# A change to a kernel

A Trainium2 kernel in Tile for eight cores. Each change is traced through the code before it is run; then its result is given, and at the end why.

## The inputs

From the reference program:

~~~python
kernel_name = 'mk_cond_seq_d2_seqx_r4_830f2a'
~~~

The reference program's inputs, by name, type and shape, before any split over the cores:

~~~text
x: bfloat16 [8, 512, 256]
cond_256: bfloat16 [8, 64]
L0_cond_attn_gamma_w: bfloat16 [256, 64]
L0_cond_attn_beta_w: bfloat16 [256, 64]
L0_cond_W_q: bfloat16 [256, 256]
L0_cond_W_k: bfloat16 [256, 256]
L0_cond_W_v: bfloat16 [256, 256]
L0_cond_W_o: bfloat16 [256, 256]
L0_cond_attn_alpha_w: bfloat16 [256, 64]
L0_cond_ffn_gamma_w: bfloat16 [256, 64]
L0_cond_ffn_beta_w: bfloat16 [256, 64]
L0_cond_gate_w: bfloat16 [1024, 256]
L0_cond_hidden_w: bfloat16 [1024, 256]
L0_cond_out_w: bfloat16 [256, 1024]
L0_cond_out_b: bfloat16 [256]
L0_cond_ffn_alpha_w: bfloat16 [256, 64]
L1_cond_norm_w: bfloat16 [256, 64]
L1_cond_up_w: bfloat16 [2048, 256]
L1_cond_down_w: bfloat16 [256, 1024]
~~~

## The kernel

This version passes the check below.

~~~python
from contextlib import ExitStack
import numpy as np
import concourse.bass as bass
import concourse.tile as tile
from concourse import mybir
from concourse.kernels.custom_comms.operand import get_peer_info
from concourse.libnrt import PhysicalAddress, logical_to_physical_core_id
from concourse.masks import make_identity
BF = mybir.dt.bfloat16
F16 = mybir.dt.float16
F32 = mybir.dt.float32
I32 = mybir.dt.int32
ALU = mybir.AluOpType
ACT = mybir.ActivationFunctionType
AX = mybir.AxisListType
ET = mybir.EngineType
P = 128
D = 256
H = 16
FF = 1024
EPS = 1e-6
SAFE = 60.0
def input_shard_spec():
    b = ("core_a", "core_b", "hbm")
    return {
        "x": (b, None, None), "cond_256": (b, None),
        "L0_cond_gate_w": (b, None), "L0_cond_hidden_w": (b, None), "L1_cond_up_w": (b, None),
        "L0_cond_out_w": (None, b), "L1_cond_down_w": (None, b),
    }
def kernel(tc, ins, outs):
    nc = tc.nc
    out = outs[0]
    PSUM = bass.MemoryType.PSUM
    hm_d = nc.inline_tensor((np.arange(P)[:, None] // 16 == np.arange(8)[None, :]).astype(np.float32))
    with (
        tc.sbuf_pool(name="cst", bufs=1) as cst,
        tc.sbuf_pool(name="wk", bufs=2) as wk,
        ExitStack() as es,
        ExitStack() as ms,
    ):
        ms.enter_context(tc.manual_schedule(engines={ET.PE, ET.Activation, ET.DVE, ET.SP, ET.Pool}))
        ybuf = cst.tile([P, 8, 4, D], BF, name="ybuf")
        gh = cst.tile([P, 8, 2, 2, P], BF, name="gh")
        od = cst.tile([P, 8, 2 * D + 2], BF, name="od")
        uT = cst.tile([P, 8, 2, D], BF, name="uT")
        cc = es.enter_context(tc.collective(replica_groups=[list(range(8))],
                                            shared_outs=[ybuf[:], gh[:], od[:], uT[:]], sems=7))
        ident = cst.tile([P, P], BF, name="ident")
        make_identity(nc, ident[:])
        warm = cst.tile([P, 4], F32, name="warm")
        nc.gpsimd.memset(warm[:], -0.5)
        def load(eng, n, shape, pat, **kw):
            t = cst.tile(shape, BF, name="n_" + n)
            eng.dma_start(t[:], ins[n].rearrange(pat, **kw))
            return t
        x_sb = cst.tile([P, 4, D], BF, name="x_sb")
        nc.sync.dma_start(x_sb[:], ins["x"][0].rearrange("(p q) d -> p q d", p=P))
        cond_names = [
            "L0_cond_attn_gamma_w", "L0_cond_attn_beta_w", "L0_cond_attn_alpha_w",
            "L0_cond_ffn_gamma_w", "L0_cond_ffn_beta_w", "L0_cond_ffn_alpha_w", "L1_cond_norm_w",
        ]
        cw = cst.tile([P, 7, 2, 64], BF, name="cw")
        tb = cst.tile([P, 64], BF, name="tb")
        hm = cst.tile([P, 8], F32, name="hm")
        wn = {}
        for i in range(2):
            nc.scalar.dma_start(cw[:, i], ins[cond_names[i]].rearrange("(c p) t -> p c t", p=P))
        nc.sync.dma_start(tb[:], ins["cond_256"][0:1, :].broadcast_to([P, 64]))
        for n in ("W_k", "W_q", "W_v"):
            wn[n] = load(nc.sync, "L0_cond_" + n, [P, 2, D], "(c p) i -> p c i", p=P)
        nc.gpsimd.dma_start(hm[:], hm_d[:, :])
        gs = load(nc.gpsimd, "L0_cond_gate_w", [P, D], "p i -> p i")
        hs = load(nc.gpsimd, "L0_cond_hidden_w", [P, D], "p i -> p i")
        os_ = load(nc.sync, "L0_cond_out_w", [P, 2, P], "(c p) i -> p c i", p=P)
        ds_ = load(nc.sync, "L1_cond_down_w", [P, 2, P], "(c p) i -> p c i", p=P)
        us = load(nc.sync, "L1_cond_up_w", [P, 2, D], "(c p) i -> p c i", p=P)
        for i in range(2, 7):
            nc.sync.dma_start(cw[:, i], ins[cond_names[i]].rearrange("(c p) t -> p c t", p=P))
        won = load(nc.sync, "L0_cond_W_o", [P, 2, D], "(c p) i -> p c i", p=P)
        outb = load(nc.sync, "L0_cond_out_b", [1, D], "(o d) -> o d", o=1)
        exps = cst.tile([P, 1], F32, name="exps")
        nc.scalar.activation(exps[:], warm[:, 0:1], ACT.Exp)
        ones_f = cst.tile([P, P], F32, name="ones_f")
        nc.vector.memset(ones_f[:], 1.0)
        ones_b = cst.tile([P, P], BF, name="ones_b")
        nc.vector.memset(ones_b[:], 1.0)
        vaug = cst.tile([P, 4, H, 17], BF, name="vaug")
        nc.vector.memset(vaug[:, :, :, 16:17], 1.0)
        wkM = cst.tile([P, 2, 2, D], BF, name="wkM")
        nc.vector.memset(wkM[:], 0.0)
        def rsqrt(dst, ss, n):
            v = wk.tile([P, n], F32, name=f"rs_v{n}")
            nc.gpsimd.tensor_scalar(v[:], ss, 1.0 / D, EPS, ALU.mult, ALU.add)
            nc.gpsimd.tensor_tensor(dst, v[:], warm[:, 0:n], ALU.pow)
        def sumsq_a(acc, src):
            j = wk.tile([P, D], BF, name="sqa")
            nc.scalar.activation(j[:], src, ACT.Square, accum_out=acc)
        def sumsq_v(acc, src):
            j = wk.tile([P, D], BF, name="sqj")
            nc.vector.scalar_tensor_tensor(j[:], src, 1.0, src, ALU.mult, ALU.mult, accum_out=acc)
        ss = cst.tile([P, 4], F32, name="ss1")
        for q in range(2):
            sumsq_v(ss[:, q : q + 1], x_sb[:, q])
        for q in range(2, 4):
            sumsq_a(ss[:, q : q + 1], x_sb[:, q])
        r1 = cst.tile([P, 4], F32, name="r1")
        rsqrt(r1[:], ss[:], 4)
        xn = cst.tile([P, 4, D], BF, name="xn")
        cv = cst.tile([P, 7, 2], F32, name="cv")
        def cond_vec(lo, hi, eng):
            n = 2 * (hi - lo)
            cprod = cst.tile([P, n, 64], F32, name=f"cprod{lo}")
            eng.tensor_tensor(
                cprod[:], cw[:, lo:hi].rearrange("p a c t -> p (a c) t"),
                tb[:].unsqueeze(1).broadcast_to([P, n, 64]), ALU.mult)
            return cprod
        def cond_red(cprod, lo, hi):
            nc.vector.tensor_reduce(cv[:, lo:hi].rearrange("p a c -> p (a c)"), cprod[:], AX.X, ALU.add)
        cond_red(cond_vec(0, 2, nc.vector), 0, 2)
        for q in range(4):
            nc.vector.tensor_scalar(xn[:, q], x_sb[:, q], r1[:, q : q + 1], None, ALU.mult)
        o_nat = cst.tile([P, 4, D], BF, name="o_nat")
        oT = cst.tile([P, 2, 512], BF, name="oT")
        hT = cst.tile([P, 2, 512], BF, name="hT")
        h2T = cst.tile([P, 2, 512], BF, name="h2T")
        h3T = cst.tile([P, 2, 512], BF, name="h3T")
        qT = cst.tile([P, 2, 512], BF, name="qT")
        kM = cst.tile([P, 2, 2, 512], BF, name="kM")
        x2 = cst.tile([P, 4, D], F32, name="x2")
        x3 = cst.tile([P, 4, D], F32, name="x3")
        yo = cst.tile([P, 4, D], BF, name="yo")
        aT = cst.tile([P, 8, 512], BF, name="aT")
        wT = {n: cst.tile([P, 2, D], BF, name="t" + n) for n in ("W_q", "W_k", "W_v")}
        woT = cst.tile([P, 2, D], BF, name="woT")
        wo_s = cst.tile([P, 2, D], BF, name="wo_s")
        dq = cst.tile([P, 8, D], F16, name="dq")
        dT = cst.tile([P, 8, D], BF, name="dT")
        owT = cst.tile([P, 8, D], BF, name="owT")
        arow = cst.tile([P, D], BF, name="arow")
        wm = cst.tile([P, 2], F32, name="wm")
        brow = cst.tile([1, D], BF, name="brow")
        def evac_v(dst, ps):
            nc.vector.tensor_copy(dst, ps)
        def evac_a(dst, ps):
            nc.scalar.copy(dst, ps)
        ident16 = cst.tile([P, P], F16, name="ident16")
        nc.gpsimd.tensor_copy(ident16[:], ident[:])
        def tr_blocks(pool, dst, srcs, evac, idn=None, dt=BF):
            ps = pool.tile([P, 8, P], dt, name="g")
            for i, s in enumerate(srcs):
                nc.tensor.transpose(ps[:, i], s, ident[:] if idn is None else idn)
            evac(dst, ps[:, 0 : len(srcs)])
        def w256(pool, src, dst, evac):
            tr_blocks(pool, dst[:].rearrange("p k (c o) -> p (k c) o", c=2),
                      [src[:, c, k * P : (k + 1) * P] for k in range(2) for c in range(2)], evac)
        def tq(q):
            return bass.ds(q * P, P)
        def td(t, q):
            return t[:].rearrange("p q d -> p (q d)")[:, bass.ds(q * D, D)]
        def tile_oT(pool, q):
            ps = pool.tile([P, 2, P], BF, name="g")
            for c in range(2):
                nc.tensor.transpose(ps[:, c], o_nat[:].rearrange("p q d -> p (q d)")[:, bass.ds(q * D + c * P, P)], ident[:])
            nc.vector.tensor_copy(oT[:, :, tq(q)], ps[:])
        def tile_wo(pool, q):
            ps = pool.tile([P, D], F32, name="g")
            for k in range(2):
                nc.tensor.matmul(ps[:], oT[:, k, tq(q)], woT[:, k], start=k == 0, stop=k == 1)
            nc.vector.tensor_tensor(td(x2, q), ps[:], td(x_sb, q), ALU.add)
        def sums(xin, q, act):
            s1 = wk.tile([P, 1], F32, name="s1q", bufs=4)
            (sumsq_a if act else sumsq_v)(s1[:], td(xin, q))
            return s1
        def rs(s1):
            r = wk.tile([P, 1], F32, name="rq", bufs=4)
            rsqrt(r[:], s1[:], 1)
            return r
        def xnorm(xin, q, r, eng):
            t = wk.tile([P, D], BF, name="xq", bufs=4)
            if eng is nc.scalar:
                nc.scalar.mul(t[:], td(xin, q), r[:])
            else:
                eng.tensor_scalar(t[:], td(xin, q), r[:], 1.0, ALU.mult, ALU.mult)
            return t
        def norm_T(t, dst, q, gi, bi, act):
            ps = psG.tile([P, 2, P], BF, name="g")
            for c in range(2):
                nc.tensor.transpose(ps[:, c], t[:, c * P : (c + 1) * P], ident[:])
            for c in range(2):
                d_ = dst[:, c, tq(q)]
                g_, b_ = cv[:, gi, c : c + 1], cv[:, bi, c : c + 1] if bi is not None else 0.0
                if act:
                    nc.scalar.activation(d_, ps[:, c], ACT.Identity, bias=b_, scale=g_)
                elif bi is None:
                    nc.vector.tensor_scalar(d_, ps[:, c], g_, None, ALU.mult)
                else:
                    nc.vector.tensor_scalar(d_, ps[:, c], g_, b_, ALU.mult, ALU.add)
        def ffn1_mm(pool, name, q, g, off=False):
            t = tq(q)
            ghf = gh[:].rearrange("p r i k o -> p (r i k o)")
            ps = pool.tile([P, 2, 2, P], F32, name=name)
            for i in range(2):
                for f in range(2):
                    for k in range(2):
                        nc.tensor.matmul(ps[:, i, f], ghf[:, bass.ds(g * 1024 + f * 512 + i * 256 + k * P, P)], h2T[:, k, t],
                                         start=k == 0, stop=k == 1)
            th = wk.tile([P, 2, P], F32, name="th")
            nc.scalar.activation(th[:], ps[:, 0], ACT.Tanh, scale=0.5)
            hb = None
            if off:
                hb = wk.tile([P, 2, P], BF, name="hb")
                nc.scalar.copy(hb[:], ps[:, 1])
            return ps, th, hb
        def ffn1_mul(pg, q, g):
            ps, th, hb = pg
            u = wk.tile([P, 2, P], BF, name="u")
            nc.vector.scalar_tensor_tensor(u[:], th[:], 1.0, ps[:, 0], ALU.add, ALU.mult)
            (nc.vector if hb is None else nc.gpsimd).tensor_tensor(
                aT[:, bass.ds(2 * g, 2), tq(q)], u[:], ps[:, 1] if hb is None else hb[:], ALU.mult)
        def ffn1_g(pool, name, q, g, off=False):
            ffn1_mul(ffn1_mm(pool, name, q, g, off), q, g)
        def out_a(pool, q):
            ps = pool.tile([P, D], F32, name="g")
            nc.tensor.matmul(ps[:], ones_b[0:1, :], brow[:], start=True, stop=False)
            for f in range(4):
                nc.tensor.matmul(ps[:], aT[:, f, tq(q)], owT[:, f], start=False, stop=False)
            return ps
        def out_b(ps, q):
            for f in range(4, 8):
                nc.tensor.matmul(ps[:], aT[:, f, tq(q)], owT[:, f], start=False, stop=f == 7)
            nc.vector.tensor_tensor(td(x3, q), ps[:], td(x2, q), ALU.add)
        def ffn1_out(pool, q):
            out_b(out_a(pool, q), q)
        with (
            tc.tile_pool(name="psS", bufs=2, space=PSUM) as psS,
            tc.tile_pool(name="psO", bufs=2, space=PSUM) as psO,
            tc.tile_pool(name="psG", bufs=2, space=PSUM) as psG,
            tc.sbuf_pool(name="pT", bufs=10) as ppT,
        ):
            def heat(n):
                dummy = psO.tile([P, P], F32, name="o")
                for _ in range(n):
                    nc.tensor.matmul(dummy[:], ident[:], ident[:], start=True, stop=True)
            heat(24)
            pw = psS.tile([P, 2, 4, 2, P], BF, name="s")
            for i, w in enumerate((wn["W_k"], wn["W_q"])):
                for k in range(2):
                    for c in range(2):
                        nc.tensor.transpose(pw[:, i, 2 * k + c, 0], w[:, c, k * P : (k + 1) * P], ident[:])
            for e in range(2):
                nc.scalar.copy(wkM[:, e].rearrange("p k (c g e d) -> p (k c) g e d", c=2, g=4, e=2)[:, :, :, e],
                               pw[:, 0, :, 0].rearrange("p a (g e d) -> p a g e d", g=4, e=2)[:, :, :, e])
            pv = psS.tile([P, 2, 4, 2, P], BF, name="s")
            for k in range(2):
                for c in range(2):
                    nc.tensor.transpose(pv[:, 0, 2 * k + c, 0], wn["W_v"][:, c, k * P : (k + 1) * P], ident[:])
            nc.vector.tensor_copy(wT["W_v"][:].rearrange("p k (c o) -> p (k c) o", c=2), pv[:, 0, :, 0])
            nc.scalar.copy(wT["W_q"][:].rearrange("p k (c o) -> p (k c) o", c=2), pw[:, 1, :, 0])
            gh_m = cst.tile([P, 4, P], BF, name="gh_m")
            od_m = cst.tile([P, 2 * D + 2], BF, name="od_m")
            up_m = cst.tile([P, 4, P], BF, name="up_m")
            def send(i, dst, src):
                inc = cc.remote_dma_broadcast_einops(dst, src, remote_sem=cc.sems[4 + i], repeat="R p f -> S p R f")
                cc.wait_inc(cc.sems[4 + i], inc, acquire=[dst])
            tr_blocks(psG, gh_m[:], [w[:, k * P : (k + 1) * P] for w in (gs, hs) for k in range(2)], evac_a)
            send(0, gh[:].rearrange("p r i k o -> p r (i k o)"), gh_m[:].rearrange("p a o -> p (a o)"))
            dsum = cst.tile([P, 1], F32, name="dsum")
            nc.vector.tensor_reduce(dsum[:], ds_[:], AX.XY, ALU.add, apply_absolute_value=True)
            nc.vector.tensor_copy(od_m[:, 2 * D : 2 * D + 1], dsum[:])
            nc.vector.tensor_tensor(od_m[:, 2 * D + 1 :], dsum[:], od_m[:, 2 * D : 2 * D + 1], ALU.subtract)
            tr_blocks(psG, od_m[:, 0 : 2 * D].rearrange("p (a o) -> p a o", a=4), [w[:, c] for w in (os_, ds_) for c in range(2)], evac_a)
            send(1, od[:], od_m[:])
            ph = [psS.tile([P, 4, P], BF, name="s"), psO.tile([P, 4, P], BF, name="o")]
            for c in range(2):
                for q in range(4):
                    nc.tensor.transpose(ph[c][:, q], xn[:, q, c * P : (c + 1) * P], ident[:])
            hT4 = hT[:].rearrange("p c (q t) -> p c q t", q=4)
            nc.scalar.activation(hT4[:, 0], ph[0][:], ACT.Identity, bias=cv[:, 1, 0:1], scale=cv[:, 0, 0:1])
            nc.vector.tensor_scalar(hT4[:, 1], ph[1][:], cv[:, 0, 1:2], cv[:, 1, 1:2], ALU.mult, ALU.add)
            heat(13)
            def q_proj(ps, c, t0, n):
                t = slice(t0, t0 + n)
                for k in range(2):
                    nc.tensor.matmul(ps, wT["W_q"][:, k, c * P : (c + 1) * P], hT[:, k, t], start=k == 0, stop=k == 1)
                nc.vector.tensor_copy(qT[:, c, t], ps)
            def k_mm(ps, c, e, t0, n):
                for k in range(2):
                    nc.tensor.matmul(ps, wkM[:, e, k, c * P : (c + 1) * P], hT[:, k, t0 : t0 + n], start=k == 0, stop=k == 1)
            def k_proj(c, e):
                ps = psG.tile([P, 512], F32, name="g")
                k_mm(ps[:], c, e, 0, 512)
                nc.vector.tensor_copy(kM[:, e, c], ps[:])
            def q_g(c, t0, n):
                q_proj(psG.tile([P, n], F32, name="g")[:], c, t0, n)
            def v_proj(g):
                ps = psG.tile([P, 2, D], F32, name="g")
                for i in range(2):
                    for k in range(2):
                        nc.tensor.matmul(ps[:, i], hT[:, k, (2 * g + i) * P : (2 * g + i + 1) * P], wT["W_v"][:, k],
                                         start=k == 0, stop=k == 1)
                nc.vector.tensor_copy(vaug[:, 2 * g : 2 * g + 2, :, 0:16], ps[:].rearrange("p a (h d) -> p a h d", h=H))
            k0 = [psG.tile([P, 256], F32, name="g") for _ in range(2)]
            for e in range(2):
                k_mm(k0[e][:], 0, e, 0, 256)
            nc.vector.tensor_copy(kM[:, 0, 0, 0:256], k0[0][:])
            nc.scalar.copy(kM[:, 1, 0, 0:256], k0[1][:])
            q_proj(psO.tile([P, P], F32, name="o")[:], 0, 0, P)
            k1 = psO.tile([P, 2, 256], F32, name="o")
            for e in range(2):
                k_mm(k1[:, e], 0, e, 256, 256)
            nc.vector.tensor_copy(kM[:, :, 0, 256:512], k1[:])
            def S_step(q, c, j0, kp):
                s = psS.tile([P, 2, 2, 2, P], F32, name="s")
                for e in range(2):
                    for kc in range(2):
                        for i in range(2):
                            r = 32 * (j0 + i)
                            k0_ = (2 * kp + kc) * P
                            nc.tensor.matmul(s[:, i, e, kc], kM[r : r + 32, e, c, k0_ : k0_ + P],
                                             qT[r : r + 32, c, q * P : (q + 1) * P], start=True, stop=True)
                pt = ppT.tile([P, 2, 2, 2, P], BF, name="pt")
                nc.scalar.activation(pt[:], s[:], ACT.Exp, scale=0.25)
                return pt
            def new_o():
                hold["o"] = psO.tile([P, 512], F32, name="o")
                hold["open"] = False
            def AV_half(q, c, j0, pts, kp):
                hold["open"] = kp == 0
                o = hold["o"][:, 0:68].rearrange("p (h d) -> p h d", h=4)
                n = 8 * kp
                for i in range(2):
                    for e in range(2):
                        for kc in range(2):
                            nc.tensor.matmul(o[:, 2 * i + e], pts[kp][:, i, e, kc],
                                             vaug[:, 2 * kp + kc, 8 * c + 2 * (j0 + i) + e], start=n == 0, stop=n == 15)
                            n += 1
                if kp == 0:
                    return
                h0 = 8 * c + 2 * j0
                rec = wk.tile([P, 4, 1], F32, name="rec")
                nc.vector.reciprocal(rec[:], o[:, :, 16:17])
                dst = o_nat[:, q, h0 * 16 : h0 * 16 + 64].rearrange("p (h d) -> p h d", h=4)
                nc.vector.tensor_tensor(dst, o[:, :, 0:16], rec[:].broadcast_to([P, 4, 16]), ALU.mult)
            def AV(st):
                AV_half(*st, 0)
                AV_half(*st, 1)
            wsum = cst.tile([P, 1], F32, name="wsum")
            def down_a():
                nc.vector.tensor_reduce(wsum[:], od[:, :, 2 * D :], AX.XY, ALU.add)
            def down_b():
                ps = psG.tile([P, 1], F32, name="g")
                nc.tensor.matmul(ps[:], ones_f[:], wsum[:], start=True, stop=True)
                nc.vector.tensor_scalar(wm[:, 0:1], ps[:], 1.0 / (D * FF), 1e-5, ALU.mult, ALU.max)
                nc.vector.reciprocal(wm[:, 1:2], wm[:, 0:1])
            def down_c(hf, op):
                t = slice(4 * hf, 4 * hf + 4)
                if op == 0:
                    nc.gpsimd.tensor_scalar(dq[:, t], od[:, t, D : 2 * D], wm[:, 1:2], 1536.0, ALU.mult, ALU.add)
                elif op == 1:
                    nc.vector.tensor_scalar(dq[:, t], dq[:, t], 1537.0, 1535.0, ALU.min, ALU.max)
                else:
                    nc.vector.tensor_scalar(dT[:, t], dq[:, t], -1536.0, None, ALU.add)
            def ow_mul(hf):
                t = slice(4 * hf, 4 * hf + 4)
                nc.gpsimd.tensor_tensor(owT[:, t], od[:, t, 0:D], arow[:].unsqueeze(1).broadcast_to([P, 4, D]), ALU.mult)
            def cond_a():
                hold["cp"] = cond_vec(2, 7, nc.gpsimd)
            def cond_b():
                cond_red(hold["cp"], 2, 7)
                nc.vector.tensor_scalar(cv[:, 6], cv[:, 6], 1.0, None, ALU.add)
                for c in range(2):
                    nc.gpsimd.tensor_scalar(wo_s[:, c], won[:, c], cv[:, 2, c : c + 1], 1.0, ALU.mult, ALU.mult)
                dg = cst.tile([P, 2, P], BF, name="dg")
                for c in range(2):
                    nc.vector.tensor_scalar(dg[:, c], ident[:], cv[:, 5, c : c + 1], None, ALU.mult)
                hold["dg"] = dg
            def alpha_row():
                ps = psG.tile([P, D], F32, name="g")
                for c in range(2):
                    nc.tensor.matmul(ps[:, c * P : (c + 1) * P], ones_b[:], hold["dg"][:, c], start=True, stop=True)
                nc.vector.tensor_scalar(arow[:], ps[:], 0.5, None, ALU.mult)
                nc.vector.scalar_tensor_tensor(brow[:], arow[0:1, :], 2.0, outb[:], ALU.mult, ALU.mult)
            def up_send():
                tr_blocks(psG, up_m[:], [us[:, a, k * P : (k + 1) * P] for k in range(2) for a in range(2)], evac_v)
                send(2, uT[:].rearrange("p r k o -> p r (k o)"), up_m[:].rearrange("p a o -> p (a o)"))
            kf = cst.tile([P, 2, 512], BF, name="kf")
            mx = cst.tile([P, 2, 2], F32, name="mx")
            def bound_p(c):
                nc.gpsimd.tensor_tensor(kf[:, c], kM[:, 0, c], kM[:, 1, c], ALU.add)
            def bound_k(c):
                nc.vector.tensor_reduce(mx[:, 1, c : c + 1], kf[:, c], AX.X, ALU.max, apply_absolute_value=True)
            def bound_q(c):
                nc.vector.tensor_reduce(mx[:, 0, c : c + 1], qT[:, c], AX.X, ALU.max, apply_absolute_value=True)
            def bound_a():
                prod = cst.tile([P, 2], F32, name="prod")
                nc.vector.tensor_tensor(prod[:], mx[:, 0], mx[:, 1], ALU.mult)
                hold["prod"] = prod
            def bound_b():
                ps = psG.tile([1, 2, 8], F32, name="g")
                for c in range(2):
                    nc.tensor.matmul(ps[:, c], hold["prod"][:, c : c + 1], hm[:], start=True, stop=True)
                bm = cst.tile([1, 1], F32, name="bm")
                nc.vector.tensor_reduce(bm[:], ps[:], AX.XY, ALU.max)
                nc.vector.tensor_scalar(flag[:], bm[:], SAFE / 0.25, None, ALU.is_gt)
            def rload():
                hold["redo"] = nc.values_load(flag[0:1, 0:1], skip_runtime_bounds_check_because="a comparison wrote 0 or 1")
            flag = cst.tile([1, 1], I32, name="flag")
            hold = {}
            def heat_g(n):
                for _ in range(n // 2):
                    nc.tensor.matmul(hold["o"][:, 256:512], ident[:], hT[:, 0, 0:256], start=not hold["open"], stop=not hold["open"])
            L = lambda f, *a: lambda: f(*a)
            def wo_n(q):
                tile_wo(psG, q)
                hold["s2", q] = sums(x2, q, False)
                hold["r2", q] = rs(hold["s2", q])
            def out_1(q):
                hold["po"] = out_a(psG, q)
            def out_n(q):
                out_b(hold["po"], q)
                hold["s3", q] = sums(x3, q, False)
                hold["r3", q] = rs(hold["s3", q])
            def x_n(key, xin, q):
                hold["x" + key, q] = xnorm(xin, q, hold["r" + key, q], nc.vector)
            def n2(q):
                norm_T(hold["x2", q], h2T, q, 3, 4, False)
            def n3(q):
                norm_T(hold["x3", q], h3T, q, 6, None, False)
            G = lambda q, g: L(ffn1_g, psG, "g", q, g)
            fill = {
                0: (0, [L(k_proj, 1, 0)], 0, [L(k_proj, 1, 1)]),
                1: (0, [L(q_g, 1, 0, 512), cond_a], 0, [L(q_g, 0, P, 384)]),
                2: (0, [L(v_proj, 0), L(bound_p, 0)], 0, [L(v_proj, 1)]),
                3: (8, [up_send], 6, [cond_b, L(bound_p, 1)]),
                4: (6, [down_a, L(bound_q, 0)], 4, [L(w256, psG, wo_s, woT, evac_v), alpha_row]),
                5: (4, [L(tile_oT, psG, 0), L(ow_mul, 0)], 4, [L(wo_n, 0), down_b, L(bound_q, 1)]),
                6: (6, [L(x_n, "2", x2, 0), L(ow_mul, 1), L(bound_k, 0)], 6, [L(n2, 0)]),
                7: (2, [G(0, 0)], 2, [G(0, 1)]),
                8: (2, [G(0, 2), L(down_c, 0, 0)], 2, [G(0, 3)]),
                9: (6, [L(tile_oT, psG, 1), L(bound_k, 1)], 2, [L(out_1, 0), L(wo_n, 1)]),
                10: (2, [L(out_n, 0), L(x_n, "2", x2, 1), bound_a], 6, [L(n2, 1), L(down_c, 1, 0)]),
                11: (2, [L(x_n, "3", x3, 0), G(1, 0)], 2, [G(1, 1), L(down_c, 0, 1)]),
                12: (2, [G(1, 2), L(n3, 0)], 2, [G(1, 3), bound_b]),
                13: (6, [L(tile_oT, psG, 2), L(down_c, 1, 1), L(down_c, 0, 2)], 2, [L(out_1, 1), L(down_c, 1, 2), L(wo_n, 2)]),
                14: (4, [L(out_n, 1), L(x_n, "2", x2, 2)], 6, [rload, L(n2, 2), L(x_n, "3", x3, 1)]),
                15: (4, [G(2, 0), L(n3, 1)], 8, []),
            }
            done = []
            for pi in range(16):
                st = (pi // 4, pi // 2 % 2, pi % 2 * 2)
                pts = []
                for kp in range(2):
                    pts.append(S_step(*st, kp))
                    whole = {(3, 0): 0, (3, 1): 1, (4, 0): 2, (4, 1): 3}.get((pi, kp))
                    if whole is not None or (pi > 4 and kp == 0):
                        new_o()
                    if pi > 2:
                        heat_g(fill[pi][2 * kp])
                    if whole is not None:
                        AV(done[whole])
                    elif pi > 4:
                        AV_half(*done[pi - 1], kp)
                    for fn in fill[pi][2 * kp + 1]:
                        fn()
                done.append((*st, pts))
            st = {}
            def f2_gate(q):
                gl = wk.tile([P, 2, 512], BF, name="gl")
                psg = psS.tile([P, 2, 512], F32, name="s")
                for n in range(2):
                    for k in range(2):
                        nc.tensor.matmul(psg[:, n], h3T[:, k, q * P : (q + 1) * P],
                                         uT[:, 4 + 2 * n : 6 + 2 * n, k], start=k == 0, stop=k == 1)
                nc.scalar.activation(gl[:], psg[:], ACT.Gelu)
                st[q] = gl
            def f2_val(q, via_act=False):
                psv = psS.tile([P, 2, 512], F32, name="s")
                f2_val_n(q, psv, 0)
                f2_val_n(q, psv, 1, via_act)
            def f2_val_n(q, psv, n, via_act=False):
                for k in range(2):
                    nc.tensor.matmul(psv[:, n], h3T[:, k, q * P : (q + 1) * P],
                                     uT[:, 2 * n : 2 * n + 2, k], start=k == 0, stop=k == 1)
                if n == 0:
                    return
                hq = wk.tile([P, 2, 512], BF, name="hq")
                st[q] = (st[q], psv, hq)
                if via_act:
                    f2_vb(q)
            def f2_vb(q):
                gl, psv, hq = st[q]
                vb = wk.tile([P, 2, 512], BF, name="vb")
                nc.scalar.copy(vb[:], psv[:])
                st[q] = (gl, vb, hq)
            def f2_mul(q, eng=nc.vector):
                gl, psv, hq = st[q]
                eng.tensor_tensor(hq[:], psv[:], gl[:], ALU.mult)
            def f2_max(q):
                hq = st[q][2]
                am = wk.tile([P, 1], F32, name="am")
                nc.vector.tensor_reduce(am[:], hq[:].rearrange("p a b -> p (a b)"), AX.X, ALU.max, apply_absolute_value=True)
                st[q] = (hq, am)
            def f2_q(q):
                hq, am = st[q]
                sc = wk.tile([P, 2], F32, name="sc")
                nc.vector.tensor_scalar(sc[:, 1:2], am[:], 1e-5, 1.0 / 127.0, ALU.max, ALU.mult)
                nc.vector.reciprocal(sc[:, 0:1], sc[:, 1:2])
                qi = wk.tile([P, 8, P], F16, name="qi")
                nc.vector.tensor_scalar(qi[:].rearrange("p a b -> p (a b)"), hq[:].rearrange("p a b -> p (a b)"),
                                        sc[:, 0:1], 1536.0, ALU.mult, ALU.add)
                dsc = wk.tile([P, 1], F32, name="dsc")
                nc.vector.tensor_tensor(dsc[:], sc[:, 1:2], wm[:, 0:1], ALU.mult)
                st[q] = (qi, dsc)
            def f2_tr(q):
                qi, dsc = st[q]
                pst = psG.tile([P, 8, P], F16, name="g")
                for f in range(8):
                    nc.tensor.transpose(pst[:, f], qi[:, f], ident16[:])
                qT2 = wk.tile([P, 8, P], BF, name="qT2")
                nc.scalar.activation(qT2[:], pst[:], ACT.Copy, bias=-1536.0)
                st[q] = (qT2, dsc)
            def f2_down(q, yo_too=True):
                qT2, dsc = st[q]
                psy = psO.tile([P, D], F32, name="o")
                for f in range(8):
                    nc.tensor.matmul(psy[:], qT2[:, f], dT[:, f], start=f == 0, stop=f == 7)
                st[q] = (psy, dsc)
                if yo_too:
                    f2_yo(q)
            def f2_yo(q):
                psy, dsc = st[q]
                nc.vector.scalar_tensor_tensor(yo[:, q], psy[:], dsc[:], x3[:, q], ALU.mult, ALU.add)
            def heat_s(n):
                dummy = psS.tile([P, 512], F32, name="s")
                for _ in range(n):
                    nc.tensor.matmul(dummy[:], ident[:], hT[:, 0], start=True, stop=True)
            new_o()
            AV(done[15])
            with tc.If(hold["redo"] != 0):
                with tc.For_i(0, 2) as c, tc.For_i(0, 2) as e, tc.For_i(0, 4) as q:
                    qs = wk.tile([P, P], BF, name="qs")
                    ks = wk.tile([P, 512], BF, name="ks")
                    nc.vector.tensor_copy(qs[:], qT[:].rearrange("p c t -> p (c t)")[:, bass.ds(c * 512 + q * P, P)])
                    nc.vector.tensor_copy(ks[:], kM[:].rearrange("p e c t -> p (e c t)")[:, bass.ds(e * 1024 + c * 512, 512)])
                    for j in range(4):
                        s = psS.tile([P, 512], F32, name="s")
                        nc.tensor.matmul(s[:], qs[32 * j : 32 * j + 32], ks[32 * j : 32 * j + 32], start=True, stop=True)
                        mr = wk.tile([P, 2], F32, name="mr")
                        nc.vector.tensor_reduce(mr[:, 0:1], s[:], AX.X, ALU.max)
                        nc.vector.tensor_scalar(mr[:, 1:2], mr[:, 0:1], -0.25, None, ALU.mult)
                        pe_ = wk.tile([P, 512], BF, name="pe_")
                        nc.scalar.activation(pe_[:], s[:], ACT.Exp, bias=mr[:, 1:2], scale=0.25)
                        pst = psG.tile([P, 4, P], BF, name="g")
                        for kc in range(4):
                            nc.tensor.transpose(pst[:, kc], pe_[:, kc * P : (kc + 1) * P], ident[:])
                        pq = wk.tile([P, 4, P], BF, name="pq")
                        nc.vector.tensor_copy(pq[:], pst[:])
                        o = psO.tile([P, 17], F32, name="o")
                        for kc in range(4):
                            nc.tensor.matmul(o[:], pq[:, kc], vaug[:].rearrange("p k h d -> p (k h d)")[
                                :, bass.ds(c * 136 + e * 17 + (kc * H + 2 * j) * 17, 17)], start=kc == 0, stop=kc == 3)
                        rec = wk.tile([P, 1], F32, name="rrec")
                        nc.vector.reciprocal(rec[:], o[:, 16:17])
                        nc.vector.tensor_scalar(o_nat[:].rearrange("p q d -> p (q d)")[
                            :, bass.ds(q * D + c * P + e * 16 + j * 32, 16)], o[:, 0:16], rec[:], None, ALU.mult)
                with tc.For_i(0, 3) as q:
                    tile_oT(psG, q)
                    tile_wo(psG, q)
                    t = xnorm(x2, q, rs(sums(x2, q, False)), nc.vector)
                    norm_T(t, h2T, q, 3, 4, False)
                    with tc.For_i(0, 4) as g:
                        ffn1_g(psG, "g", q, g)
                    ffn1_out(psG, q)
                    t = xnorm(x3, q, rs(sums(x3, q, False)), nc.vector)
                    norm_T(t, h3T, q, 6, None, False)
            heat_s(3)
            tile_oT(psG, 3)
            ffn1_g(psO, "o", 2, 1)
            tile_wo(psG, 3)
            r2 = rs(sums(x2, 3, False))
            ffn1_g(psO, "o", 2, 2)
            t2 = xnorm(x2, 3, r2, nc.vector)
            pg3 = ffn1_mm(psO, "o", 2, 3)
            nc.scalar.activation(exps[:], warm[:, 0:1], ACT.Gelu)
            f2_gate(0)
            psv0 = psS.tile([P, 2, 512], F32, name="s")
            f2_val_n(0, psv0, 0)
            norm_T(t2, h2T, 3, 3, 4, False)
            ffn1_mul(pg3, 2, 3)
            f2_val_n(0, psv0, 1)
            ffn1_g(psO, "o", 3, 0)
            ffn1_g(psG, "g", 3, 1, True)
            ffn1_g(psO, "o", 3, 2)
            ffn1_g(psG, "g", 3, 3, True)
            f2_vb(0)
            f2_gate(1)
            f2_mul(0, nc.gpsimd)
            ffn1_out(psG, 3)
            r4 = rs(sums(x3, 3, True))
            f2_val(1, True)
            ffn1_out(psG, 2)
            r3 = rs(sums(x3, 2, True))
            f2_max(0)
            t4 = xnorm(x3, 3, r4, nc.vector)
            f2_mul(1)
            norm_T(t4, h3T, 3, 6, None, True)
            t3 = xnorm(x3, 2, r3, nc.vector)
            f2_q(0)
            f2_gate(3)
            f2_tr(0)
            f2_max(1)
            norm_T(t3, h3T, 2, 6, None, True)
            f2_val(3, True)
            f2_q(1)
            f2_down(0, False)
            f2_mul(3)
            f2_gate(2)
            f2_yo(0)
            f2_tr(1)
            f2_max(3)
            f2_val(2, True)
            f2_down(1, False)
            f2_q(3)
            f2_mul(2)
            f2_tr(3)
            f2_yo(1)
            f2_max(2)
            f2_down(3, False)
            f2_q(2)
            f2_yo(3)
            heat_s(2)
            f2_tr(2)
            f2_down(2)
            ms.close()
        for arm in tc.SwitchCoreId([ET.Pool, ET.SP], n=256):
            r = arm.logical % 8
            base = arm.logical - r
            addr = [PhysicalAddress.from_phys(logical_to_physical_core_id(base + k, arm.node_id_4), node_id=arm.node_id_4)
                    for k in range(8)]
            if r == 0:
                total = sum(bin(get_peer_info(addr[k], addr[0]).peer_dma_mask).count("1") for k in range(1, 8))
                cc.wait_entry_barrier(synchronizes=[ybuf[:]])
                for q in range(4):
                    nc.sync.dma_start(out[0].rearrange("(p q) d -> p q d", p=P)[:, q], yo[:, q])
                    cc.wait_inc(cc.sems[q], total, acquire=[ybuf[:, :, q]])
                    nc.sync.dma_start(out[1:8].rearrange("b (p q) d -> p b q d", p=P)[:, :, q], ybuf[:, 1:8, q])
            else:
                peer = get_peer_info(addr[r], addr[0])
                for q in range(4):
                    cc.remote_dma(ybuf[:, r, q], yo[:, q], remote_sem=cc.sems[q], pid=peer.peer_pid, routing_id=peer.peer_routing_id,
                                  dma_engine_mask=peer.peer_dma_mask)
~~~

## The check

Each version is built for the chip and then run in the instruction-level simulator with its race detector on. The run must end, and the outputs must be finite and agree with the reference within bounds. A version can fail by a data race, a semaphore race, a deadlock, NaN or inf, wrong values, a read of memory that it has not written, or a refusal by the build. The simulator fills memory that was never written with NaN and refuses most reads of bytes that still belong to an earlier tile. Tile gives a tile its slot at its first write; tiles of one tag take their slots in the order in which the code first writes them, while other ready work may be reordered; a deadlock over slots is found when the kernel is built.

## Change 1, to the kernel above

~~~diff
--- before.py
+++ after.py
@@ -465,7 +465,7 @@
                 done.append((*st, pts))
             st = {}
             def f2_gate(q):
-                gl = wk.tile([P, 2, 512], BF, name="gl")
+                gl = wk.tile([P, 2, 512], BF, name="gl", bufs=3)
                 psg = psS.tile([P, 2, 512], F32, name="s")
                 for n in range(2):
                     for k in range(2):
@@ -483,13 +483,13 @@
                                      uT[:, 2 * n : 2 * n + 2, k], start=k == 0, stop=k == 1)
                 if n == 0:
                     return
-                hq = wk.tile([P, 2, 512], BF, name="hq")
+                hq = wk.tile([P, 2, 512], BF, name="hq", bufs=3)
                 st[q] = (st[q], psv, hq)
                 if via_act:
                     f2_vb(q)
             def f2_vb(q):
                 gl, psv, hq = st[q]
-                vb = wk.tile([P, 2, 512], BF, name="vb")
+                vb = wk.tile([P, 2, 512], BF, name="vb", bufs=3)
                 nc.scalar.copy(vb[:], psv[:])
                 st[q] = (gl, vb, hq)
             def f2_mul(q, eng=nc.vector):
@@ -497,18 +497,18 @@
                 eng.tensor_tensor(hq[:], psv[:], gl[:], ALU.mult)
             def f2_max(q):
                 hq = st[q][2]
-                am = wk.tile([P, 1], F32, name="am")
+                am = wk.tile([P, 1], F32, name="am", bufs=4)
                 nc.vector.tensor_reduce(am[:], hq[:].rearrange("p a b -> p (a b)"), AX.X, ALU.max, apply_absolute_value=True)
                 st[q] = (hq, am)
             def f2_q(q):
                 hq, am = st[q]
-                sc = wk.tile([P, 2], F32, name="sc")
+                sc = wk.tile([P, 2], F32, name="sc", bufs=4)
                 nc.vector.tensor_scalar(sc[:, 1:2], am[:], 1e-5, 1.0 / 127.0, ALU.max, ALU.mult)
                 nc.vector.reciprocal(sc[:, 0:1], sc[:, 1:2])
-                qi = wk.tile([P, 8, P], F16, name="qi")
+                qi = wk.tile([P, 8, P], F16, name="qi", bufs=3)
                 nc.vector.tensor_scalar(qi[:].rearrange("p a b -> p (a b)"), hq[:].rearrange("p a b -> p (a b)"),
                                         sc[:, 0:1], 1536.0, ALU.mult, ALU.add)
-                dsc = wk.tile([P, 1], F32, name="dsc")
+                dsc = wk.tile([P, 1], F32, name="dsc", bufs=4)
                 nc.vector.tensor_tensor(dsc[:], sc[:, 1:2], wm[:, 0:1], ALU.mult)
                 st[q] = (qi, dsc)
             def f2_tr(q):
@@ -516,7 +516,7 @@
                 pst = psG.tile([P, 8, P], F16, name="g")
                 for f in range(8):
                     nc.tensor.transpose(pst[:, f], qi[:, f], ident16[:])
-                qT2 = wk.tile([P, 8, P], BF, name="qT2")
+                qT2 = wk.tile([P, 8, P], BF, name="qT2", bufs=3)
                 nc.scalar.activation(qT2[:], pst[:], ACT.Copy, bias=-1536.0)
                 st[q] = (qT2, dsc)
             def f2_down(q, yo_too=True):
@@ -575,54 +575,56 @@
                     norm_T(t, h3T, q, 6, None, False)
             heat_s(3)
             tile_oT(psG, 3)
-            ffn1_g(psO, "o", 2, 1)
+            pg1 = ffn1_mm(psO, "o", 2, 1)
             tile_wo(psG, 3)
             r2 = rs(sums(x2, 3, False))
-            ffn1_g(psO, "o", 2, 2)
+            ffn1_mul(pg1, 2, 1)
+            pg2 = ffn1_mm(psO, "o", 2, 2)
             t2 = xnorm(x2, 3, r2, nc.vector)
-            pg3 = ffn1_mm(psO, "o", 2, 3)
             nc.scalar.activation(exps[:], warm[:, 0:1], ACT.Gelu)
             f2_gate(0)
             psv0 = psS.tile([P, 2, 512], F32, name="s")
             f2_val_n(0, psv0, 0)
             norm_T(t2, h2T, 3, 3, 4, False)
-            ffn1_mul(pg3, 2, 3)
-            f2_val_n(0, psv0, 1)
+            ffn1_mul(pg2, 2, 2)
+            ffn1_g(psO, "o", 2, 3)
             ffn1_g(psO, "o", 3, 0)
             ffn1_g(psG, "g", 3, 1, True)
+            f2_val_n(0, psv0, 1)
             ffn1_g(psO, "o", 3, 2)
             ffn1_g(psG, "g", 3, 3, True)
             f2_vb(0)
             f2_gate(1)
-            f2_mul(0, nc.gpsimd)
+            f2_mul(0)
             ffn1_out(psG, 3)
-            r4 = rs(sums(x3, 3, True))
+            r4 = rs(sums(x3, 3, False))
+            f2_max(0)
             f2_val(1, True)
-            ffn1_out(psG, 2)
+            po = out_a(psG, 2)
+            t4 = xnorm(x3, 3, r4, nc.vector)
+            norm_T(t4, h3T, 3, 6, None, True)
+            f2_mul(1)
+            out_b(po, 2)
             r3 = rs(sums(x3, 2, True))
-            f2_max(0)
-            t4 = xnorm(x3, 3, r4, nc.vector)
-            f2_mul(1)
-            norm_T(t4, h3T, 3, 6, None, True)
-            t3 = xnorm(x3, 2, r3, nc.vector)
             f2_q(0)
             f2_gate(3)
             f2_tr(0)
             f2_max(1)
+            t3 = xnorm(x3, 2, r3, nc.vector)
+            f2_val(3, True)
             norm_T(t3, h3T, 2, 6, None, True)
-            f2_val(3, True)
             f2_q(1)
+            f2_gate(2)
             f2_down(0, False)
             f2_mul(3)
-            f2_gate(2)
+            f2_val(2, True)
+            f2_max(3)
+            f2_tr(1)
+            f2_q(3)
             f2_yo(0)
-            f2_tr(1)
-            f2_max(3)
-            f2_val(2, True)
             f2_down(1, False)
-            f2_q(3)
+            f2_tr(3)
             f2_mul(2)
-            f2_tr(3)
             f2_yo(1)
             f2_max(2)
             f2_down(3, False)
~~~

### Trace

1. The diff, hunk by hunk.
- `f2_gate`: tag `gl` gets `bufs=3` (pool default 2).
- `f2_val_n`, `f2_vb`: tags `hq` and `vb` get 3.
- `f2_max`, `f2_q`: `am`, `sc` and `dsc` get 4, `qi` gets 3.
- `f2_tr`: `qT2` gets 3.
- Tail, first half: `ffn1_g(psO, "o", 2, 1)` is split into `pg1 = ffn1_mm` and a later `ffn1_mul(pg1, 2, 1)`. The split tile is now g=2 (`pg2`), and g=3 is a whole `ffn1_g`. `f2_val_n(0, psv0, 1)` moves behind the first two FFN groups of q=3.
- Tail, second half: `f2_mul(0)` goes from Pool to DVE. `r4` uses `sumsq_v`. `ffn1_out(psG, 2)` is split into `po = out_a` and `out_b`. Gate, val, tr, q, yo and max calls are reordered. No semaphore or output DMA is altered.

2. Space. Five 2 KiB tags gain one slot each: `gl`, `hq`, `vb` (2·512·2 bytes), `qi` and `qT2` (8·128·2 bytes). That is 10 KiB; the small tags add a few bytes, padded. Large residents are `ybuf` 16 KiB, `gh`, `od`, `uT` and `aT` about 8 KiB each, and `pT` 10·2 KiB = 20 KiB. The twelve or so 2 KiB activations, the 4 KiB `kM`, `x2`, `x3`, `dq`, `dT`, `owT` and the weights bring `cst` to roughly 120 KiB, and `wk` comes to under 50 KiB. The sum is about 190 KiB against the roughly 208 KiB usable that the Trainium skill (SBUF) gives. The margin is well above 5 KiB. PSUM is untouched: `psS` 2·2 banks, `psO` 2, `psG` 2, eight in all.

3. Does the `psO` rotation jam with `pg1` and `pg2`? Engine order is the written order under `manual_schedule`. `pg1` takes one slot, `ffn1_mul(pg1, 2, 1)` is its last reader and stands before `pg2`. `pg2` takes the other. Then `ffn1_mul(pg2, 2, 2)` precedes `ffn1_g(psO, "o", 2, 3)`. The `th` tag (2 slots) likewise has at most one outstanding tile when the next is written. On DVE, `ffn1_mul(pg1)` stands behind the x2 add of `tile_wo(psG, 3)`, whose matmuls follow `pg1`'s on PE and need only `oT` and `woT`. No cycle forms.

4. Is `psv0` held too long in `psS`? The slots go: heat dummy in A, `gate0` in B, `psv0` in A after the dummy. Between `f2_val_n(0, psv0, 0)` and `f2_vb(0)` the only PSUM tiles that the code first writes are `psG` and `psO` tiles. The next `psS` tile is that of `f2_gate(1)`, which takes B, freed by the Gelu of gate 0. `f2_val(1, True)` takes A, freed by `nc.scalar.copy(vb[:], psv[:])`, which precedes it. The two halves of `psv0` lie in separate banks (512 fp32 each), so the later `start` clears nothing of the first.

5. Are all `aT` blocks present before use? For q=2: g=0 comes from `15: (4, [G(2, 0), ...` ; g=1 from `pg1`, g=2 from `pg2`, g=3 from the whole call. `out_a(psG, 2)` reads f 0..3 and `out_b` reads f 4..7, both later. For q=3, g=0..3 are all written before `ffn1_out(psG, 3)`. `h2T` at q=3 is written by `norm_T(t2, ...)`, ahead of `ffn1_g(psO, "o", 3, 0)`. Every block has its writer.

6. Can `po` block `psG`? `po` occupies slot X, open across `norm_T(t4, ...)`, which takes Y. Y's former tile is `ffn1_out(psG, 3)`, freed by the x3 add. PE issues `out_a`, then t4's transposes, then `out_b`. The transposes wait for `t4` on DVE, which needs `r4` from Pool and `sumsq_v` on DVE, all earlier than anything depending on `po`. The Trainium skill (PSUM) says a second group's `first_mm` spoils an open one only in the same bank; X and Y are different banks, so `po`'s partial sum survives. The next `psG` tile, `f2_tr(0)`, stands after `out_b` frees X.

7. Does the state in `st` match each consumer? For q=0: `gl`, then `(gl, psv, hq)` set at n==1, then `(gl, vb, hq)`, then `f2_mul(0)` writes `hq`, and `f2_max(0)` stores `(hq, am)`. `f2_q(0)` gives `(qi, dsc)`, `f2_tr(0)`, `f2_down(0, False)` and `f2_yo(0)` follow. For q=1 the order is val, mul, max, q, tr, down, yo. For q=3: val, mul, max, q, tr, down, yo. For q=2: gate, val, mul, max, q, tr, down. Each unpack finds the tuple it expects. `po`, `pg1` and `pg2` are bound before being read.

8. Are `f2_mul(0)` on DVE and `sumsq_v` on `x3` legal? The product's inputs are `vb` and `gl`, bf16 in SBUF, starting at partition 0. `sumsq_v` with an fp32 source and bf16 `j` is the form that `out_n` runs on `x3`, with an fp32 accumulator. The quadrant hazard of the Trainium skill (VectorE) needs inputs starting in different quadrants; these do not.

9. Slot reuse in the fourth trip (order 0, 1, 3, 2). `gl2` takes `gl0`'s slot, last read by `f2_mul(0)`. `vb2` takes `vb0`'s, the same reader. `hq2` takes `hq0`'s, last read by `f2_q(0)`. `qi2` takes `qi0`'s, read by `f2_tr(0)`; `qT2` of q=2 takes that of q=0, read by `f2_down(0, False)`. All those readers stand earlier. `am`, `sc` and `dsc` have four slots for four tiles.

10. Late crossings. PE order: gate3, tr0, val3, t3 transposes, gate2, down0, val2, tr1, down1, tr3, down3. gate3 reads `h3T` at q=3, written by ACT before its Gelu. tr0 needs `qi` of q=0, from DVE after the x3 add of `out_b`, whose matmuls are earlier on PE. val3 needs slot A, freed by `vb1`. The t3 transposes need `t3`: ACT's Square precedes Gelu 3, then Pool's rsqrt, then DVE. gate2 needs slot B from Gelu 3 and `h3T` at q=2 from ACT, which precedes. val2 needs `vb3`, earlier on ACT. tr3 needs `qi` of q=3: DVE runs mul3, max3, q3, all before `f2_yo(0)`, and mul3 needs only `vb3` and `gl3`.

11. `psO` at the end: `psy` of q=0 and q=1 occupy both slots; q=3 needs the first, freed by `f2_yo(0)`, written before `f2_down(3, False)`; q=2 needs that of q=1, freed by `f2_yo(1)`. DVE's yo0 waits only on down0, issued long before. No back edge appears.

12. Weighing. Arithmetic is the same apart from the engine of one product and one square sum. All four `yo` writes remain before `ms.close()`. The riskiest new access is the `po` accumulation left open across `norm_T(t4, ...)`; it closes because `psG` has two separate banks and `out_b(po, 2)` stands before the next `psG` tile. The forecast is a pass.

Verdict before the run: it passes the check (chance of passing: 92 in 100).

### Result

The version passed the check.

## Why change 1 passed

A near version deadlocked:

~~~text
concourse.bass_interp.DeadlockException: Deadlock detected!
Tile dsc_1902 (needed by I-1903, InstTensorTensor from kernel.py::512) is waiting for a slot of tag 'dsc' (without tag= or offset=, a tile's tag is its name) of pool 'wk' (bufs=2); all of that tag's slots are held by dsc_1815, dsc_1857.
Tile o_1929 (needed by I-1930, InstMatmult from kernel.py::526) is waiting for a slot of tag 'o' (without tag= or offset=, a tile's tag is its name) of pool 'psO' (bufs=2); all of that tag's slots are held by o_1866, o_1905.
If the tiles on a line above must be live at the same time, raise bufs= for their tag or give some of them another tag.
[cut]
~~~

From that version to this one (the hunks that bear on the fault; 4 others are left out):

~~~diff
--- before.py
+++ after.py
@@ -498,16 +498,16 @@
             def f2_max(q):
                 hq = st[q][2]
-                am = wk.tile([P, 1], F32, name="am")
+                am = wk.tile([P, 1], F32, name="am", bufs=4)
                 nc.vector.tensor_reduce(am[:], hq[:].rearrange("p a b -> p (a b)"), AX.X, ALU.max, apply_absolute_value=True)
                 st[q] = (hq, am)
             def f2_q(q):
                 hq, am = st[q]
-                sc = wk.tile([P, 2], F32, name="sc")
+                sc = wk.tile([P, 2], F32, name="sc", bufs=4)
                 nc.vector.tensor_scalar(sc[:, 1:2], am[:], 1e-5, 1.0 / 127.0, ALU.max, ALU.mult)
                 nc.vector.reciprocal(sc[:, 0:1], sc[:, 1:2])
-                qi = wk.tile([P, 8, P], F16, name="qi")
+                qi = wk.tile([P, 8, P], F16, name="qi", bufs=3)
                 nc.vector.tensor_scalar(qi[:].rearrange("p a b -> p (a b)"), hq[:].rearrange("p a b -> p (a b)"),
                                         sc[:, 0:1], 1536.0, ALU.mult, ALU.add)
-                dsc = wk.tile([P, 1], F32, name="dsc")
+                dsc = wk.tile([P, 1], F32, name="dsc", bufs=4)
                 nc.vector.tensor_tensor(dsc[:], sc[:, 1:2], wm[:, 0:1], ALU.mult)
                 st[q] = (qi, dsc)
~~~

The place most easily broken is `dsc`. `f2_q` writes it, and its last reader is `f2_yo`. In the changed tail DVE runs `f2_q(0)`, `f2_q(1)` and `f2_q(3)`, all before `f2_yo(0)`, so three `dsc` tiles are live at once. `dsc = wk.tile([P, 1], F32, name="dsc", bufs=4)` gives each of the four trips its own slot.

The near version has the pool's two. Its message says `dsc_1902` waits while `dsc_1815` and `dsc_1857` hold every slot; those two are likely the tiles of q=0 and q=1. The slot would be freed by `f2_yo(0)`, which stands behind that very write in DVE's order, so neither can run. `o_1929`, likely the result tile of `f2_down(3, False)`, is a consequence: `psO`'s two slots are held by earlier tiles, likely those of q=0 and q=1, waiting for the same blocked `f2_yo` calls.

Before the change two slots sufficed, because `f2_yo(0)` was written before `f2_q(3)` and `f2_yo(1)` before `f2_q(2)`. The rule comes from the message and the code: under `manual_schedule` a tag whose tiles are written and last read on one engine needs as many slots as it has tiles live at once in that engine's written order, here three. The other raised tags have their earlier readers placed in time even with two slots; raising `dsc` alone was not run.

On a chip. No chip run of this version is shown, and a pass in the simulator leaves that open.

The trace in hindsight. Step 9 decided it, with "`am`, `sc` and `dsc` have four slots for four tiles". That closes the risk, but the step does not say that three `dsc` tiles are live before `f2_yo(0)`, so the need for the raised count goes unstated, and step 12 ranks the `po` accumulation as riskiest instead. The pass settles, for the simulator, the open accumulation of step 6, the `psO` rotation of step 11 and, from step 2, that the tiles fit, though not the estimated total itself. No step rested on left-out lines.

To carry over. When calls in a hand-scheduled tail are reordered, count for each tag, small scalars included, the most tiles that are live at once in written order, from first write to last reader, and compare the count with `bufs`.
